# A change to a kernel

A Trainium2 kernel in raw Bass. Each change is traced through the code before it is run; then its result is given, and at the end why.

## The inputs

From the reference program:

~~~python
kernel_name = 'mk_seq_postln_d2_jaxref_r8_4bf7a7'
~~~

The reference program's inputs, by name, type and shape:

~~~text
L0_attn_x: float32 [4, 512, 128]
L0_attn_wq: float32 [1024, 128]
L0_attn_w_kv_down: float32 [64, 128]
L0_attn_w_k_up: float32 [1024, 64]
L0_attn_w_v_up: float32 [1024, 64]
L0_attn_wo: float32 [128, 1024]
L0_ffn_keys: float32 [16, 128]
L0_ffn_w1: float32 [16, 512, 128]
L0_ffn_b1: float32 [16, 512]
L0_ffn_w2: float32 [16, 128, 512]
L0_ffn_b2: float32 [16, 128]
L0_ffn_rw: float32 [16, 128]
L0_ffn_rb: float32 [16]
L1_attn_Wq: float32 [128, 128]
L1_attn_Wk: float32 [128, 128]
L1_attn_Wv: float32 [128, 128]
L1_ffn_wqkv: float32 [2, 128, 1536]
L1_ffn_q_scale: float32 [2, 64]
L1_ffn_k_scale: float32 [2, 64]
L1_ffn_wo: float32 [2, 512, 128]
L1_ffn_ln_g: float32 [2, 128]
L1_ffn_ln_b: float32 [2, 128]
L1_ffn_w1: float32 [2, 128, 682]
L1_ffn_b1: float32 [2, 682]
L1_ffn_w2: float32 [2, 341, 128]
L1_ffn_b2: float32 [2, 128]
~~~

## The kernel

This version passes the check below. Parts that the changes do not touch are left out, as marked.

~~~python
# ... lines 1 to 3 stand in the diff
from concourse import mybir
ALU = mybir.AluOpType
ACT = mybir.ActivationFunctionType
AX = mybir.AxisListType
F32 = mybir.dt.float32
BF16 = mybir.dt.bfloat16
F32R = mybir.dt.float32r
P = 128
NB = 4
S = 512
D = 128
TPB = S // P
NT = NB * TPB
EPS = 1e-5
# ... lines 18 to 24 left out
FB = FF // P
# ... lines 26 to 28 left out
QUADS = NH1 // 4
LAYERS = 2
NH2 = 8
HD2 = 64
# ... lines 33 to 35 left out
HID = 341
HB = 3
HROWS = [P, P, HID - 2 * P]
class Preloaded:
    def __init__(self, nc, ctx, io):
        self.loads = []
        def tile(name, shape, dt=F32):
            return ctx.enter_context(nc.sbuf_tensor("pre_" + name, shape, dt))
        def load(dst, src):
            self.loads.append((dst, src))
        self.w1 = tile("w1", [P, 2, FF + FB])
# ... lines 47 to 64 left out
        self.wqkv = [tile(f"wqkv{i}", [P, 3, INNER]) for i in range(LAYERS)]
        self.wo = [tile(f"wo{i}", [P, INNER // P, D]) for i in range(LAYERS)]
        self.base_c = tile("base_c", [P, TPB, 2, HD2])
        self.base_s = tile("base_s", [P, TPB, 2, HD2])
        self.qks = [tile(f"qks{i}", [P, 2, HD2]) for i in range(LAYERS)]
# ... lines 70 to 88 left out
def shift_halves(nc, keep, src, b, done):
    full = keep["xT_full"]
    nc.scalar.activation(full[0:64, b, 0:S], src[0:64, :], ACT.Copy)
    nc.scalar.activation(full[64:P, b, 1:S + 1], src[64:P, :], ACT.Copy).then_inc(done, 1)
class Norm:
    def __init__(self, nc, ctx, keep, ps, banks, ready, counts, prefix, shifted=False):
        def sb(name, shape):
            return ctx.enter_context(nc.sbuf_tensor(prefix + name, shape, F32))
        def sem(name):
            return nc.alloc_semaphore(prefix + name)
        self.nc, self.keep, self.ps, self.banks, self.ready, self.counts = nc, keep, ps, banks, ready, counts
        self.shifted = shifted
# ... lines 101 to 104 left out
        self.eps = sb("eps", [P, TPB])
        self.neg_half = sb("neg_half", [P, TPB])
# ... lines 107 to 111 left out
        self.norm_done = sem("norm_done")
        self.turn_mm = sem("turn_mm")
        self.turn_ev = sem("turn_ev")
    def pool(self, pool):
        nc = self.nc
        nc.gpsimd.memset(self.eps[:, :], EPS).then_inc(self.consts, 1)
        nc.gpsimd.memset(self.neg_half[:, :], -0.5).then_inc(self.consts, 1)
# ... lines 119 to 127 left out
    def vector(self, dve):
        nc, x = self.nc, self.keep["x"]
        def moments(b):
# ... lines 131 to 137 left out
        def normalise(b):
# ... lines 139 to 166 left out
def attention0(nc, ctx, io, keep):
    def sb(name, shape, dt=F32):
        return ctx.enter_context(nc.sbuf_tensor("a_" + name, shape, dt))
    def sem(name):
        return nc.alloc_semaphore("a_" + name)
    ps = keep["ps"]
    qk_ps = ps[:, 0, :]
    o_ps = ps[:, 6, :]
    m_ps = ps[:, 7, :]
# ... lines 176 to 195 left out
    prob = sb("prob", [P, 4, S])
# ... lines 197 to 199 left out
    ones = sb("ones", [P, P])
    x, xT, ident = keep["x"], keep["xT"], keep["ident"]
# ... lines 202 to 214 left out
    qkT_ev = sem("qkT_ev")
    s_mm = sem("s_mm")
    max_done = sem("max_done")
    exp_done = sem("exp_done")
    pT_mm = sem("pT_mm")
    pT_ev = [sem(f"pT_ev{j}") for j in range(2)]
    o_mm = sem("o_mm")
    o_ev = sem("o_ev")
# ... lines 223 to 226 left out
    y_mm = sem("y_mm")
    y_add = sem("y_add")
# ... lines 229 to 232 left out
    block = ctx.enter_context(nc.Block())
# ... lines 234 to 272 left out
        def rope_sum(n, w):
            pool.wait_ge(rope_mul, 2 * n + w + 1)
            wait_past(pool, qkT_mm, 2 * n + w - 1)
            nc.gpsimd.tensor_tensor(qk_r[:, w, :, :], qk_c[:, w, :, :], qk_s[:, w, :, :], ALU.add
                                    ).then_inc(rope_add, 1)
# ... lines 278 to 314 left out
        def copy_pT(n, p):
            act.wait_ge(pT_mm, NU * n + 2 * p + 2)
            nc.scalar.activation(probT[:, 1, 0:width(p)], ps[:, 5, 0:width(p)], ACT.Copy).then_inc(pT_ev[1], 1)
        def copy_o(n):
            act.wait_ge(o_mm, n + 1)
            wait_past(act, o_norm, n)
            nc.scalar.activation(o_sb[:, :], o_ps, ACT.Copy).then_inc(o_ev, 1)
# ... lines 322 to 366 left out
        def rowmax(n, b, p, j):
            u = 2 * p + j
            dve.wait_ge(s_mm, NU * n + u + 1)
            nc.vector.tensor_reduce(negmax[:, u:u + 1], score_ps(b, p, j)[:, 0:width(p)], AX.X, ALU.max,
                                    negate=True).then_inc(max_done, 1)
        def copy_pT(n, p):
            dve.wait_ge(pT_mm, NU * n + 2 * p + 1)
            nc.vector.tensor_copy(probT[:, 0, 0:width(p)], ps[:, 4, 0:width(p)]).then_inc(pT_ev[0], 1)
        def reciprocal(n, b):
            dve.wait_ge(exp_done, NU * (n + 1))
            wait_past(dve, r_wide, n)
            nc.vector.reciprocal(rden[:, :], den[:, b % 2, :]).then_inc(recip, 1)
        def normalise(n):
            dve.wait_ge(r_mm, n + 1)
            dve.wait_ge(o_ev, n + 1)
            wait_past(dve, y_mm, n)
            nc.vector.tensor_tensor(oT[:, :], m_ps, o_sb[:, :], ALU.mult).then_inc(o_norm, 1)
# ... lines 384 to 488 left out
        def spread(n):
            pe.wait_ge(r_wide, n + 1)
            wait_past(pe, y_add, n)
            for t in range(TPB):
                ins = nc.tensor.transpose(m_ps[:, t * P:(t + 1) * P], rden_x[:, t * P:(t + 1) * P], ident[:, :])
            ins.then_inc(r_mm, 1)
# ... lines 495 to 550 left out
    def sb(name, shape, dt=F32):
        return ctx.enter_context(nc.sbuf_tensor("m_" + name, shape, dt))
    def sem(name):
        return nc.alloc_semaphore("m_" + name)
    ps = keep["ps"]
    pre = keep["pre"]
    w1, w2, b2, iota = pre.w1, pre.w2, pre.b2, pre.iota
# ... lines 558 to 570 left out
    eps = sb("eps", [P, TPB])
    neg_half = sb("neg_half", [P, TPB])
    neg_one = sb("neg_one", [P, TPB])
    ones = sb("ones", [P, P])
# ... lines 575 to 591 left out
    hid = sb("hid", [P, 2, FB, S])
    hidp = sb("hidp", [P, 2, 2, FB, S], F32R)
    x, xT, ident = keep["x"], keep["xT"], keep["ident"]
# ... lines 595 to 604 left out
    norm_done = sem("norm_done")
# ... lines 606 to 630 left out
    gelu_done = sem("gelu_done")
# ... lines 632 to 638 left out
    block = ctx.enter_context(nc.Block())
# ... lines 640 to 654 left out
        def spread(e, k):
            sp.dma_start(gate_all[:, k, :], gates_d[bass.ds(e, 1), :].broadcast_to([P, NB * S])).then_inc(g_ld[k], 16)
# ... lines 657 to 994 left out
def attention1(nc, ctx, io, keep):
    def sb(name, shape, dt=F32):
        return ctx.enter_context(nc.sbuf_tensor("c_sb_" + name, shape, dt))
    def sem(name):
        return nc.alloc_semaphore("c_" + name)
    ps = keep["ps"]
    m_ps = ps[:, 7, :]
# ... lines 1002 to 1017 left out
    x, xT, ident = keep["x"], keep["xT"], keep["ident"]
# ... lines 1019 to 1021 left out
    v_mm = sem("v_mm")
    v_ev = sem("v_ev")
# ... lines 1024 to 1032 left out
    exp_done = sem("exp_done")
# ... lines 1034 to 1045 left out
    norm = Norm(nc, ctx, keep, ps, [0, 1, 2, 3], x_add, [QUADS * (b + 1) for b in range(NB)], "cn_", shifted=True)
    block = ctx.enter_context(nc.Block())
# ... lines 1048 to 1056 left out
        last = turn - 3
# ... lines 1058 to 1105 left out
        def copy_v(b):
            act.wait_ge(v_mm, b + 1)
            nc.scalar.activation(v_all[:, b * TPB:(b + 1) * TPB, :].rearrange("p t d -> p (t d)"), o_ps, ACT.Copy
                                 ).then_inc(v_ev, 1)
# ... lines 1110 to 1121 left out
        def copy_o(m):
            act.wait_ge(pv_mm, m + 1)
            if m:
                act.wait_ge(oT_mm, m)
            nc.scalar.activation(oT[:, :], o_ps, ACT.Copy).then_inc(oT_ev, 1)
# ... lines 1127 to 1245 left out
    def _(pe):
# ... lines 1247 to 1256 left out
        def project_v(b):
            if b:
                pe.wait_ge(v_ev, b)
# ... lines 1260 to 1264 left out
            ins.then_inc(v_mm, 1)
# ... lines 1266 to 1300 left out
        def sums(m, t):
            if t == 0:
# ... lines 1303 to 1305 left out
                pe.wait_ge(exp_done, NUNIT * (m + 1))
# ... lines 1307 to 1358 left out
                    sums(m - 1, r // 2)
        turn_o(NQ - 2)
        for t in range(TPB):
# ... lines 1362 to 1382 stand in the diff
    qk_raw = sb("qk_raw", [P, 2, INNER])
    sqr = sb("sqr", [P, 2 * INNER])
    ssq = sb("ssq", [P, 2 * NH2])
    ssqc = sb("ssqc", [P, 2 * NH2])
    rn = sb("rn", [P, TPB, 2 * NH2])
    neg_half = sb("neg_half", [P, 2 * NH2])
# ... lines 1389 to 1399 left out
    prob = sb("prob", [P, 2, 2, 2 * P])
    probT = sb("probT", [P, 2, 2, 2 * P])
    rden_x = sb("rden_x", [P, NH2, HD2])
    ones = sb("ones", [P, HD2])
    o_sb = sb("o_sb", [P, INNER])
    oT = sb("oT", [P, INNER])
    x, xs, ident = keep["x"], keep["xT_full"], keep["ident"]
    inited = sem("inited")
    tab_done = sem("tab_done")
    qk_mm = sem("qk_mm")
    v_mm = sem("v_mm")
    v_ev = sem("v_ev")
# ... lines 1412 to 1421 left out
    qkT_ev = sem("qkT_ev")
# ... lines 1423 to 1425 left out
    exp_done = sem("exp_done")
    pT_mm = sem("pT_mm")
    pT_ev = [sem(f"pT_ev{k}") for k in range(2)]
    o_mm = sem("o_mm")
    recip = sem("recip")
    o_ev = sem("o_ev")
    r_wide = sem("r_wide")
    r_mm = sem("r_mm")
# ... lines 1434 to 1454 stand in the diff
                ins = nc.gpsimd.tensor_tensor(
                    qk_s[:, :, :].rearrange("p w (g d) -> p w g d", d=HD2)[:, :, :, a:a + h],
                    raw[:, :, :, h - a:2 * h - a], tab(tab_s, t, a, a + h), ALU.mult)
            ins.then_inc(rope_mul, 1)
        def norms(n, t):
# ... lines 1460 to 1472 left out
        def widen(n):
            pool.wait_ge(recip, n + 1)
# ... lines 1475 to 1494 stand in the diff
            wait_past(act, c_mul, n)
            wait_past(act, sqr_done, n)
            nc.scalar.activation(qk_raw[:, :, :], ps[:, 0:2, :], ACT.Copy).then_inc(raw_done, 1)
        def squares(n):
            act.wait_ge(raw_done, n + 1)
            wait_past(act, ssq_sum, n)
            nc.scalar.activation(sqr[:, :], qk_raw[:, :, :].rearrange("p a n -> p (a n)"), ACT.Square
# ... lines 1502 to 1508 stand in the diff
                                 ).then_inc(qkT_ev, 1)
        def copy_kT(n, t):
            act.wait_ge(qkT_mm, 2 * n + 2)
            k4 = ps[:, 1, :].rearrange("p (a n) -> p a n", n=P)
            nc.scalar.activation(kT[:, t % 2, :, WIN:KEYS], k4, ACT.Copy).then_inc(qkT_ev, 1)
            nc.scalar.activation(kT[:, (t + 1) % 2, :, 0:WIN], k4[:, :, P - WIN:P], ACT.Copy).then_inc(qkT_ev, 1)
        def exps(n, t, k):
# ... lines 1516 to 1521 stand in the diff
                u = head(k, i)
                ins = nc.scalar.activation(prob[:, k % 2, i, WIN + c.start:2 * P],
                                           ps[:, 2 + k % 2, i * KEYS + c.start:(i + 1) * KEYS], ACT.Exp,
                                           bias=negmax[:, u:u + 1], scale=rn[:, t, u:u + 1], accum_out=den[:, t % 2, u:u + 1])
            ins.then_inc(exp_done, 1)
        def copy_pT(n, t, k):
            act.wait_ge(pT_mm, PAIRS * n + k + 1)
            c = slice(0 if t else P, 2 * P)
            nc.scalar.activation(probT[:, 1, :, c], ps[:, 5, :].rearrange("p (i c) -> p i c", i=2)[:, :, c],
                                 ACT.Copy).then_inc(pT_ev[1], 1)
        def copy_o(n):
# ... lines 1533 to 1547 stand in the diff
                copy_o(n - 1)
            copy_pT(n, t, 1)
            if n + 2 < NT:
                copy_qk(n + 2)
# ... lines 1552 to 1555 left out
            copy_pT(n, t, 3)
            if n + 1 < NT:
                copy_kT(n + 1, (t + 1) % TPB)
            if n + 2 < NT:
# ... lines 1560 to 1581 stand in the diff
                                    tab(tab_c, t, 0, HD2), ALU.mult).then_inc(c_mul, 1)
        def rope_sum(n):
            dve.wait_ge(rope_mul, n + 1)
            dve.wait_ge(c_mul, n + 1)
            wait_past(dve, qkT_mm, 2 * n)
            nc.vector.tensor_tensor(qk_r[:, :, :], qk_c[:, :, :], qk_s[:, :, :], ALU.add).then_inc(rope_add, 1)
        def squares(n):
# ... lines 1589 to 1594 left out
        def rowmax(n, t, k):
# ... lines 1596 to 1602 left out
            nc.vector.tensor_tensor(negmax[:, us], negraw[:, us], rn[:, t, us], ALU.mult).then_inc(max_done, 1)
        def copy_pT(n, t, k):
            dve.wait_ge(pT_mm, PAIRS * n + k + 1)
            c = slice(0 if t else P, 2 * P)
            nc.vector.tensor_copy(probT[:, 0, :, c], ps[:, 4, :].rearrange("p (i c) -> p i c", i=2)[:, :, c]
                                  ).then_inc(pT_ev[0], 1)
        def reciprocal(n, t):
            dve.wait_ge(exp_done, PAIRS * (n + 1))
            wait_past(dve, r_wide, n)
            nc.vector.reciprocal(rden[:, :], den[:, t % 2, :]).then_inc(recip, 1)
        def normalise(n):
            dve.wait_ge(r_mm, n + 1)
            dve.wait_ge(o_ev, n + 1)
            wait_past(dve, y_mm, n)
            nc.vector.tensor_tensor(oT[:, :], m_ps, o_sb[:, :], ALU.mult).then_inc(o_norm, 1)
# ... lines 1618 to 1628 stand in the diff
                squares(n + 1)
            copy_pT(n, t, 0)
            if n + 1 < NT:
                rope_sum(n + 1)
            rowmax(n, t, 2)
            rowmax(n, t, 3)
            if n:
                normalise(n - 1)
            copy_pT(n, t, 2)
            reciprocal(n, t)
            if n + 2 < NT:
# ... lines 1640 to 1663 stand in the diff
            src = k_n if w else qk_r[:, 0, :]
            for a in range(4):
                ins = nc.tensor.transpose(ps[:, w, a * P:(a + 1) * P], src[:, a * P:(a + 1) * P], ident[:, :])
            ins.then_inc(qkT_mm, 1)
        def scores(n, t, m):
# ... lines 1669 to 1674 stand in the diff
                                 wmask[:, 1 if t else 0, c][:, None, :].broadcast_to([P, 2, KEYS - c.start]),
                                 start=True, stop=False, skip_group_check=True)
# ... lines 1677 to 1685 left out
        def turn_p(n, t, k):
            pe.wait_ge(exp_done, PAIRS * n + k + 1)
            wait_past(pe, pT_ev[k % 2], 2 * n + k // 2)
# ... lines 1689 to 1693 left out
        def values(n, t, m):
            for j in range(2):
                pe.wait_ge(pT_ev[j], 2 * n + m + 1)
            if m == 0:
                wait_past(pe, o_ev, n)
                pe.wait_ge(v_ev, n + 1)
# ... lines 1700 to 1709 left out
        def spread(n):
            pe.wait_ge(r_wide, n + 1)
            pe.wait_ge(v_ev, min(n + 3, NT))
            wait_past(pe, y_add, n)
# ... lines 1714 to 1717 left out
        def output(n):
            pe.wait_ge(o_norm, n + 1)
            for a in range(4):
# ... lines 1721 to 1733 stand in the diff
            if n + 2 < NT:
                project_qk(n + 2, (t + 2) % TPB)
            turn_p(n, t, 0)
            turn_p(n, t, 1)
# ... lines 1738 to 1744 left out
            if n + 1 < NT:
                turn_qk(n + 1, 1)
            turn_p(n, t, 3)
            if n:
# ... lines 1749 to 1762 stand in the diff
    pre = keep["pre"]
    w1, w2, b1, lgb = pre.m_w1[layer], pre.m_w2[layer], pre.m_b1[layer], pre.m_lgb[layer]
    hT = sb("hT", [P, S])
# ... lines 1766 to 1769 left out
    eps = sb("eps", [P, TPB])
    neg_half = sb("neg_half", [P, TPB])
    hn = sb("hn", [P, TPB, D])
# ... lines 1773 to 1779 stand in the diff
    h_mm = sem("h_mm")
    stats_done = sem("stats_done")
# ... lines 1782 to 1784 left out
    hn_done = sem("hn_done")
    hn_mm = sem("hn_mm")
    hn_ev = sem("hn_ev")
    g_mm = sem("g_mm")
    a_mm = sem("a_mm")
    gelu_done = sem("gelu_done")
    hid_done = sem("hid_done")
    y_mm = sem("y_mm")
# ... lines 1793 to 1815 stand in the diff
            nc.scalar.activation(hT[64:P, 1:S], ps[64:P, 0, 0:S - 1], ACT.Copy).then_inc(x1_ev, 1)
        def copy_hn(b):
            act.wait_ge(hn_mm, b + 1)
            nc.scalar.activation(hnT[:, b % 2, :], ps[:, 2, :], ACT.Identity, scale=lgb[:, 0:1], bias=lgb[:, 1:2]
                                 ).then_inc(hn_ev, 1)
# ... lines 1821 to 1848 stand in the diff
                nc.vector.bn_stats(stats[:, b * TPB + t, :], ps[:, 1, t * P:(t + 1) * P]).then_inc(stats_done, 1)
            dve.wait_ge(stats_done, TPB * (b + 1))
# ... lines 1851 to 1853 left out
        def normalise(b):
# ... lines 1855 to 1857 left out
            for t in range(TPB):
                n = b * TPB + t
# ... lines 1860 to 1898 stand in the diff
        def turn_hn(b):
# ... lines 1900 to 1980 stand in the diff
            return ctx.enter_context(nc.sbuf_tensor("keep_" + name, shape, F32))
        def run(phase, *args):
            with nc.cleanup_on_exit(), ExitStack() as inner:
                phase(nc, inner, *args)
        ps = ctx.enter_context(nc.psum_tensor("ps", [P, 8, 512], F32))
        xT_full = tile("xT", [P, NB, S + 1])
        keep = dict(ps=ps, x=tile("x", [P, NT, D]), ident=tile("ident", [P, P]),
                    xT_full=xT_full, xT=xT_full[:, :, 1:S + 1], pre=Preloaded(nc, ctx, io))
        for phase in (attention0, experts0, attention1):
# ... lines 1990 to 1999 stand in the diff
    angle = np.arange(length, dtype=f32)[:, None] * inv[None, :].astype(f32)
    angle = np.concatenate([angle, angle], 1)
# ... lines 2002 to 2031 left out
def layouts(i):
# ... lines 2033 to 2057 left out
    b1 = np.zeros((LAYERS, 2, HB * P), np.float32)
# ... lines 2059 to 2063 left out
def kernel(**inputs):
# ... lines 2065 to 2070 left out
    io = {name: nc.dram_tensor(name, a.shape, mybir.dt.from_np(a.dtype), kind="ExternalInput").ap()
# ... lines 2072 to 2076 left out
~~~

## The check

Each version is built for the chip and then run in the instruction-level simulator with its race detector on. The run must end, and the outputs must be finite and agree with the reference within bounds. A version can fail by a data race, a semaphore race, a deadlock, NaN or inf, wrong values, a read of memory that it has not written, or a refusal by the build. The simulator fills memory that was never written with NaN and refuses most reads of bytes that still belong to an earlier tile.

## Change 1, to the kernel above

~~~diff
--- before.py
+++ after.py
@@ -1,3 +1,4 @@
+from collections import namedtuple
 from contextlib import ExitStack
 import numpy as np
 import concourse.bass as bass
@@ -1362,21 +1363,38 @@
             sums(NQ - 1, t)
         turn_o(NQ - 1)
         norm.tensor(pe)
-def local_attention(nc, ctx, io, keep, layer):
+class Tiles:
+    def __init__(self, nc, ctx):
+        self.nc, self.ctx, self.known = nc, ctx, {}
+    def tile(self, name, shape):
+        if name not in self.known:
+            self.known[name] = self.ctx.enter_context(self.nc.sbuf_tensor(name, shape, F32))
+        return self.known[name]
+Local = namedtuple("Local", "tables gpsimd scalar vector tensor qkT_ev exp_done pT_ev o_ev y_add")
+LocalPool = namedtuple("LocalPool", "clear start step")
+LocalScalar = namedtuple("LocalScalar", "start step last copy_qk squares copy_v copy_qT copy_kT")
+LocalVector = namedtuple("LocalVector", "clear start step last rope_c squares rope_sum")
+LocalTensor = namedtuple("LocalTensor", "start step last project_qk project_v turn_qk")
+Mlp = namedtuple("Mlp", "gpsimd scalar vector tensor x1_ev hn_ev hn_done gelu_done hid_done x2_ev f_norm_done")
+MlpPool = namedtuple("MlpPool", "clear deviation add_x3 final_deviation")
+MlpScalar = namedtuple("MlpScalar", "shift copy_hn batch last")
+MlpVector = namedtuple("MlpVector", "moments normalise batch last")
+MlpTensor = namedtuple("MlpTensor", "turn_x turn_h turn_hn up batch last")
+def local_attention(nc, keep, tiles, layer):
     def head(k, i):
         return 4 * (k // 2) + 2 * i + k % 2
     def keys(t):
         return slice(0 if t else WIN, KEYS)
-    def sb(name, shape, dt=F32):
-        return ctx.enter_context(nc.sbuf_tensor(f"l{layer}_sb_" + name, shape, dt))
+    def sb(name, shape):
+        return tiles.tile("l_sb_" + name, shape)
     def sem(name):
         return nc.alloc_semaphore(f"l{layer}_" + name)
     ps = keep["ps"]
     o_ps = ps[:, 6, :]
     m_ps = ps[:, 7, :]
     PAIRS = NH2 // 2
-    tab_c = sb("tab_c", [P, TPB, 2, HD2])
-    tab_s = sb("tab_s", [P, TPB, 2, HD2])
+    tab_c = sb(f"tab_c{layer}", [P, TPB, 2, HD2])
+    tab_s = sb(f"tab_s{layer}", [P, TPB, 2, HD2])
     pre = keep["pre"]
     wqkv, wo, qks = pre.wqkv[layer], pre.wo[layer], pre.qks[layer]
     base_c, base_s, wmask, identb = pre.base_c, pre.base_s, pre.wmask, pre.identb
@@ -1434,21 +1452,29 @@
     o_norm = sem("o_norm")
     y_mm = sem("y_mm")
     y_add = sem("y_add")
-    block = ctx.enter_context(nc.Block())
     def tab(tile, t, a, b):
         return tile[:, t, :, a:b][:, :, None, :].broadcast_to([P, 2, NH2, b - a])
-    def each_tile(eng, step):
-        for n in range(NT):
-            step(n, n % TPB)
-    @block.gpsimd
-    def _(pool):
-        nc.gpsimd.memset(neg_half[:, :], -0.5).then_inc(inited, 1)
-        nc.gpsimd.memset(prob[:, :, :, :], 0.0).then_inc(inited, 1)
-        nc.gpsimd.memset(ones[:, :], 1.0).then_inc(inited, 1)
-        pool.wait_ge(inited, 4)
+    def v_ps(n):
+        return m_ps if n else ps[:, 2, :]
+    def tables(eng):
+        h = HD2 // 2
+        eng.tensor_tensor(tab_c[:, :, :, :], base_c[:, :, :, :],
+                          qks[:, None, :, :].broadcast_to([P, TPB, 2, HD2]), ALU.mult).then_inc(tab_done, 1)
+        for a in (0, h):
+            eng.tensor_tensor(tab_s[:, :, :, a:a + h], base_s[:, :, :, a:a + h],
+                              qks[:, None, :, h - a:2 * h - a].broadcast_to([P, TPB, 2, h]), ALU.mult
+                              ).then_inc(tab_done, 1)
+    def gpsimd(pool):
+        def clear():
+            nc.gpsimd.memset(neg_half[:, :], -0.5).then_inc(inited, 1)
+            nc.gpsimd.memset(prob[:, :, :, :], 0.0).then_inc(inited, 1)
+            nc.gpsimd.memset(ones[:, :], 1.0).then_inc(inited, 1)
+            pool.wait_ge(inited, 4)
         h = HD2 // 2
         raw = qk_raw[:, :, :].rearrange("p w (g d) -> p w g d", d=HD2)
         def rope_s(n, t):
+            if n == 0:
+                pool.wait_ge(tab_done, 3)
             pool.wait_ge(raw_done, n + 1)
             wait_past(pool, rope_add, n)
             for a in (0, h):
@@ -1475,20 +1501,18 @@
             wait_past(pool, r_mm, n)
             nc.gpsimd.tensor_tensor(rden_x[:, :, :], rden[:, :, None].broadcast_to([P, NH2, HD2]),
                                     ones[:, None, :].broadcast_to([P, NH2, HD2]), ALU.mult).then_inc(r_wide, 1)
-        pool.wait_ge(tab_done, 3)
-        rope_s(0, 0)
-        norms(0, 0)
-        rope_s(1, 1)
-        def step(n, t):
+        def start():
+            rope_s(0, 0)
+            norms(0, 0)
+            rope_s(1, 1)
+        def step(n):
             if n + 1 < NT:
-                norms(n + 1, (t + 1) % TPB)
+                norms(n + 1, (n + 1) % TPB)
             widen(n)
             if n + 2 < NT:
-                rope_s(n + 2, (t + 2) % TPB)
-        each_tile(pool, step)
-    @block.scalar
-    def _(act):
-        act.wait_ge(inited, 4)
+                rope_s(n + 2, (n + 2) % TPB)
+        return LocalPool(clear, start, step)
+    def scalar(act):
         def copy_qk(n):
             act.wait_ge(qk_mm, n + 1)
             wait_past(act, rope_mul, n)
@@ -1502,7 +1526,7 @@
                                  ).then_inc(sqr_done, 1)
         def copy_v(n, t):
             act.wait_ge(v_mm, n + 1)
-            nc.scalar.activation(v[:, t, :], m_ps, ACT.Copy).then_inc(v_ev, 1)
+            nc.scalar.activation(v[:, t, :], v_ps(n), ACT.Copy).then_inc(v_ev, 1)
         def copy_qT(n, t):
             act.wait_ge(qkT_mm, 2 * n + 1)
             nc.scalar.activation(qT[:, t % 2, :, :], ps[:, 0, :].rearrange("p (a n) -> p a n", n=P), ACT.Copy
@@ -1516,6 +1540,8 @@
             c = keys(t)
             j = PAIRS * n + k
             act.wait_ge(max_done, j + 1)
+            if layer == 0 and n == 0 and k == 0:
+                act.wait_ge(inited, 4)
             if k == 0:
                 wait_past(act, recip, n - 1)
             for i in range(2):
@@ -1533,15 +1559,17 @@
             act.wait_ge(o_mm, n + 1)
             wait_past(act, o_norm, n)
             nc.scalar.activation(o_sb[:, :], o_ps, ACT.Copy).then_inc(o_ev, 1)
-        copy_qk(0)
-        squares(0)
-        copy_v(0, 0)
-        copy_qk(1)
-        copy_qT(0, 0)
-        copy_kT(0, 0)
-        squares(1)
-        copy_v(1, 1)
-        def step(n, t):
+        def start():
+            copy_qk(0)
+            squares(0)
+            copy_v(0, 0)
+            copy_qk(1)
+            copy_qT(0, 0)
+            copy_kT(0, 0)
+            squares(1)
+            copy_v(1, 1)
+        def step(n):
+            t = n % TPB
             exps(n, t, 0)
             exps(n, t, 1)
             if n:
@@ -1560,22 +1588,26 @@
                 squares(n + 2)
             if n + 2 < NT:
                 copy_v(n + 2, (t + 2) % TPB)
-        each_tile(act, step)
-        copy_o(NT - 1)
-    @block.vector
-    def _(dve):
-        nc.vector.memset(xs[64:P, :, 0:1], 0.0).then_inc(inited, 1)
-        dve.wait_ge(inited, 4)
-        h = HD2 // 2
-        nc.vector.tensor_tensor(tab_c[:, :, :, :], base_c[:, :, :, :],
-                                qks[:, None, :, :].broadcast_to([P, TPB, 2, HD2]), ALU.mult).then_inc(tab_done, 1)
-        for a in (0, h):
-            nc.vector.tensor_tensor(tab_s[:, :, :, a:a + h], base_s[:, :, :, a:a + h],
-                                    qks[:, None, :, h - a:2 * h - a].broadcast_to([P, TPB, 2, h]), ALU.mult
-                                    ).then_inc(tab_done, 1)
-        dve.wait_ge(tab_done, 3)
+        def last(mlp):
+            n, t = NT - 1, TPB - 1
+            exps(n, t, 0)
+            exps(n, t, 1)
+            copy_o(n - 1)
+            copy_pT(n, t, 1)
+            mlp.shift(0)
+            exps(n, t, 2)
+            exps(n, t, 3)
+            copy_pT(n, t, 3)
+            copy_o(n)
+            mlp.copy_hn(0)
+        return LocalScalar(start, step, last, copy_qk, squares, copy_v, copy_qT, copy_kT)
+    def vector(dve):
+        def clear():
+            nc.vector.memset(xs[64:P, :, 0:1], 0.0).then_inc(inited, 1)
         raw = qk_raw[:, :, :].rearrange("p w (g d) -> p w g d", d=HD2)
         def rope_c(n, t):
+            if n == 0:
+                dve.wait_ge(tab_done, 3)
             dve.wait_ge(raw_done, n + 1)
             wait_past(dve, rope_add, n)
             nc.vector.tensor_tensor(qk_c[:, :, :].rearrange("p w (g d) -> p w g d", d=HD2), raw,
@@ -1618,11 +1650,13 @@
         def add_y(n):
             dve.wait_ge(y_mm, n + 1)
             nc.vector.tensor_tensor(x[:, n, :], m_ps[:, 0:D], x[:, n, :], ALU.add).then_inc(y_add, 1)
-        rope_c(0, 0)
-        squares(0)
-        rope_sum(0)
-        rope_c(1, 1)
-        def step(n, t):
+        def start():
+            rope_c(0, 0)
+            squares(0)
+            rope_sum(0)
+            rope_c(1, 1)
+        def step(n):
+            t = n % TPB
             rowmax(n, t, 0)
             rowmax(n, t, 1)
             if n + 1 < NT:
@@ -1640,24 +1674,46 @@
                 rope_c(n + 2, (t + 2) % TPB)
             if n:
                 add_y(n - 1)
-        each_tile(dve, step)
-        normalise(NT - 1)
-        add_y(NT - 1)
-    @block.tensor
-    def _(pe):
-        pe.wait_ge(inited, 4)
+        def last(mlp):
+            n, t = NT - 1, TPB - 1
+            rowmax(n, t, 0)
+            rowmax(n, t, 1)
+            copy_pT(n, t, 0)
+            rowmax(n, t, 2)
+            rowmax(n, t, 3)
+            normalise(n - 1)
+            copy_pT(n, t, 2)
+            reciprocal(n, t)
+            mlp.moments(0)
+            add_y(n - 1)
+            mlp.normalise(0)
+            normalise(n)
+            add_y(n)
+        return LocalVector(clear, start, step, last, rope_c, squares, rope_sum)
+    def tensor(pe, ahead):
         def shifted(n, t):
             return xs[:, n // TPB, t * P:(t + 1) * P]
         def project_qk(n, t):
+            if n == 0 and ahead is None:
+                pe.wait_ge(inited, 4)
+            elif n == 0:
+                pe.wait_ge(ahead.x1_ev, 2 * NB)
+                pe.wait_ge(ahead.hn_done, NB)
+            if ahead is not None:
+                pe.wait_ge(ahead.x2_ev, n // TPB + 1)
             wait_past(pe, raw_done, n)
             wait_past(pe, qkT_ev, 3 * (n - 1))
             for w in range(2):
                 ins = nc.tensor.matmul(ps[:, w, :], shifted(n, t), wqkv[:, w, :], start=True, stop=True)
             ins.then_inc(qk_mm, 1)
         def project_v(n, t):
+            if n == 0 and ahead is not None:
+                pe.wait_ge(ahead.hn_ev, NB)
+            if n == 1 and ahead is not None:
+                pe.wait_ge(ahead.x2_ev, NB)
             wait_past(pe, y_add, n - 2)
             wait_past(pe, v_ev, n)
-            nc.tensor.matmul(m_ps, shifted(n, t), wqkv[:, 2, :], start=True, stop=True).then_inc(v_mm, 1)
+            nc.tensor.matmul(v_ps(n), shifted(n, t), wqkv[:, 2, :], start=True, stop=True).then_inc(v_mm, 1)
         def turn_qk(n, w):
             pe.wait_ge(raw_done, min(n + 2, NT))
             pe.wait_ge(qk_norm if w else rope_add, n + 1)
@@ -1669,6 +1725,11 @@
             c = keys(t)
             if m == 0:
                 pe.wait_ge(qkT_ev, 3 * n + 3)
+            if n == 0 and m == 0:
+                pe.wait_ge(v_ev, 1)
+                if ahead is not None:
+                    pe.wait_ge(ahead.gelu_done, HB * NB)
+                    pe.wait_ge(ahead.hid_done, HB * NB)
             wait_past(pe, exp_done, PAIRS * n + 2 * m)
             for j in range(2):
                 nc.tensor.matmul(ps[:, 2 + j, 0:2 * KEYS].rearrange("p (i c) -> p i c", i=2)[:, :, c], identb[:, :],
@@ -1721,13 +1782,15 @@
                 ins = nc.tensor.matmul(m_ps[:, 0:D], oT[:, a * P:(a + 1) * P], wo[:, a, :],
                                        start=(a == 0), stop=(a == 3))
             ins.then_inc(y_mm, 1)
-        project_qk(0, 0)
-        project_v(0, 0)
-        project_qk(1, 1)
-        project_v(1, 1)
-        turn_qk(0, 0)
-        turn_qk(0, 1)
-        def step(n, t):
+        def start():
+            project_qk(0, 0)
+            project_v(0, 0)
+            project_qk(1, 1)
+            project_v(1, 1)
+            turn_qk(0, 0)
+            turn_qk(0, 1)
+        def step(n):
+            t = n % TPB
             scores(n, t, 0)
             if n:
                 values(n - 1, (t - 1) % TPB, 1)
@@ -1749,14 +1812,32 @@
                 output(n - 1)
             if n + 2 < NT:
                 project_v(n + 2, (t + 2) % TPB)
-        each_tile(pe, step)
-        values(NT - 1, TPB - 1, 1)
-        spread(NT - 1)
-        output(NT - 1)
-def gated_mlp(nc, ctx, io, keep, layer):
+        def last(mlp):
+            n, t = NT - 1, TPB - 1
+            scores(n, t, 0)
+            values(n - 1, t - 1, 1)
+            mlp.turn_x(0)
+            turn_p(n, t, 0)
+            turn_p(n, t, 1)
+            scores(n, t, 1)
+            values(n, t, 0)
+            spread(n - 1)
+            mlp.turn_h(0)
+            turn_p(n, t, 2)
+            turn_p(n, t, 3)
+            output(n - 1)
+            values(n, t, 1)
+            spread(n)
+            mlp.turn_x(1)
+            mlp.turn_hn(0)
+            mlp.up(0, 0)
+            output(n)
+        return LocalTensor(start, step, last, project_qk, project_v, turn_qk)
+    return Local(tables, gpsimd, scalar, vector, tensor, qkT_ev, exp_done, pT_ev, o_ev, y_add)
+def gated_mlp(nc, keep, tiles, layer):
     onward = layer + 1 < LAYERS
-    def sb(name, shape, dt=F32):
-        return ctx.enter_context(nc.sbuf_tensor(f"g{layer}_sb_" + name, shape, dt))
+    def sb(name, shape):
+        return tiles.tile("g_sb_" + name, shape)
     def sem(name):
         return nc.alloc_semaphore(f"g{layer}_" + name)
     ps = keep["ps"]
@@ -1773,7 +1854,12 @@
     hnT = sb("hnT", [P, 2, S])
     gl = sb("gl", [P, 2, S])
     hid = sb("hid", [P, 2, HB, S])
-    x, xT, ident = keep["x"], keep["xT"], keep["ident"]
+    x, x3, ident = keep["x"], keep["x3"], keep["ident"]
+    LAST = NB - 1
+    f_stats = sb("f_stats", [P, NT, 6])
+    f_mv = sb("f_mv", [P, NT, 2])
+    f_var = sb("f_var", [P, NT])
+    f_rstd = sb("f_rstd", [P, NT])
     inited = sem("inited")
     x1_mm = sem("x1_mm")
     x1_ev = sem("x1_ev")
@@ -1793,23 +1879,41 @@
     y_add = sem("y_add")
     x2_mm = sem("x2_mm")
     x2_ev = sem("x2_ev")
-    block = ctx.enter_context(nc.Block())
-    @block.gpsimd
-    def _(pool):
-        nc.gpsimd.memset(eps[:, :], EPS).then_inc(inited, 1)
-        nc.gpsimd.memset(neg_half[:, :], -0.5).then_inc(inited, 1)
-        nc.gpsimd.memset(hT[:, 0:1], 0.0).then_inc(inited, 1)
-        nc.gpsimd.memset(hid[:, :, HB - 1, :], 1.0).then_inc(inited, 1)
-        pool.wait_ge(inited, 4)
-        for b in range(NB):
+    x3_add = sem("x3_add")
+    f_stats_done = sem("f_stats_done")
+    f_mv_done = sem("f_mv_done")
+    f_var_done = sem("f_var_done")
+    f_rstd_done = sem("f_rstd_done")
+    f_norm_done = sem("f_norm_done")
+    def y_ps(b, t):
+        if b == LAST and not onward:
+            return ps[:, (7, 0, 1, 2)[t], 0:P]
+        return ps[:, 7, t * P:(t + 1) * P]
+    def gpsimd(pool):
+        def clear():
+            nc.gpsimd.memset(eps[:, :], EPS).then_inc(inited, 1)
+            nc.gpsimd.memset(neg_half[:, :], -0.5).then_inc(inited, 1)
+            nc.gpsimd.memset(hT[:, 0:1], 0.0).then_inc(inited, 1)
+            nc.gpsimd.memset(hid[:, :, HB - 1, :], 1.0).then_inc(inited, 1)
+            pool.wait_ge(inited, 4)
+        def deviation(b):
             t = slice(b * TPB, (b + 1) * TPB)
             pool.wait_ge(mv_done, b + 1)
             nc.gpsimd.tensor_tensor(var[:, t], mv[:, t, 1], eps[:, :], ALU.add).then_inc(var_done, 1)
             pool.wait_ge(var_done, b + 1)
             nc.gpsimd.tensor_tensor(rstd[:, t], var[:, t], neg_half[:, :], ALU.pow).then_inc(rstd_done, 1)
-    @block.scalar
-    def _(act):
-        act.wait_ge(inited, 4)
+        def add_x3(b):
+            ts = slice(b * TPB, (b + 1) * TPB)
+            pool.wait_ge(x1_mm, b + 1)
+            nc.gpsimd.tensor_tensor(x[:, ts, :], x[:, ts, :], x3[:, ts, :], ALU.add).then_inc(x3_add, 1)
+        def final_deviation(b):
+            t = slice(b * TPB, (b + 1) * TPB)
+            pool.wait_ge(f_mv_done, b + 1)
+            nc.gpsimd.tensor_tensor(f_var[:, t], f_mv[:, t, 1], eps[:, :], ALU.add).then_inc(f_var_done, 1)
+            pool.wait_ge(f_var_done, b + 1)
+            nc.gpsimd.tensor_tensor(f_rstd[:, t], f_var[:, t], neg_half[:, :], ALU.pow).then_inc(f_rstd_done, 1)
+        return MlpPool(clear, deviation, add_x3, final_deviation)
+    def scalar(act):
         def shift(b):
             act.wait_ge(x1_mm, b + 1)
             nc.scalar.activation(hT[0:64, :], ps[0:64, 0, :], ACT.Copy).then_inc(x1_ev, 1)
@@ -1821,28 +1925,39 @@
         def copy_x2(b):
             act.wait_ge(x2_mm, b + 1)
             shift_halves(nc, keep, ps[:, 7, :], b, x2_ev)
-        shift(0)
-        copy_hn(0)
-        for b in range(NB):
+        def gelu(b, k):
+            r = HROWS[k]
+            n = b * HB + k
+            act.wait_ge(g_mm, n + 1)
+            if n >= 2:
+                act.wait_ge(hid_done, n - 1)
+            nc.scalar.activation(gl[0:r, n % 2, :], ps[0:r, 3 + n % 2, :], ACT.Gelu, bias=b1[0:r, 1, k:k + 1]
+                                 ).then_inc(gelu_done, 1)
+        def batch(b):
             if b + 1 < NB:
                 shift(b + 1)
             for k in range(HB):
-                r = HROWS[k]
-                n = b * HB + k
-                act.wait_ge(g_mm, n + 1)
-                if n >= 2:
-                    act.wait_ge(hid_done, n - 1)
-                nc.scalar.activation(gl[0:r, n % 2, :], ps[0:r, 3 + n % 2, :], ACT.Gelu, bias=b1[0:r, 1, k:k + 1]
-                                     ).then_inc(gelu_done, 1)
+                gelu(b, k)
             if b + 1 < NB:
                 copy_hn(b + 1)
             if onward and b:
                 copy_x2(b - 1)
-        if onward:
-            copy_x2(NB - 1)
-    @block.vector
-    def _(dve):
-        dve.wait_ge(inited, 4)
+        def last(local):
+            local.copy_qk(0)
+            local.squares(0)
+            gelu(LAST, 0)
+            local.copy_v(0, 0)
+            gelu(LAST, 1)
+            gelu(LAST, 2)
+            copy_x2(LAST - 1)
+            local.copy_qk(1)
+            local.copy_qT(0, 0)
+            copy_x2(LAST)
+            local.copy_kT(0, 0)
+            local.squares(1)
+            local.copy_v(1, 1)
+        return MlpScalar(shift, copy_hn, batch, last)
+    def vector(dve):
         def moments(b):
             dve.wait_ge(h_mm, b + 1)
             for t in range(TPB):
@@ -1860,39 +1975,92 @@
                 ins = nc.vector.tensor_scalar(hn[:, t, :], ps[:, 1, t * P:(t + 1) * P], mv[:, n, 0:1],
                                               rstd[:, n:n + 1], ALU.subtract, ALU.mult)
             ins.then_inc(hn_done, 1)
-        moments(0)
-        normalise(0)
-        for b in range(NB):
-            for k in range(HB):
-                r = HROWS[k]
-                n = b * HB + k
-                if b + 1 < NB and k == 1:
-                    moments(b + 1)
-                if b + 1 < NB and k == 2:
-                    normalise(b + 1)
-                dve.wait_ge(gelu_done, n + 1)
-                dve.wait_ge(a_mm, n + 1)
-                if k == 0 and b >= 2:
-                    dve.wait_ge(y_mm, b - 1)
-                nc.vector.scalar_tensor_tensor(hid[0:r, b % 2, k, :], ps[0:r, 5 + n % 2, :], b1[0:r, 0, k:k + 1],
-                                               gl[0:r, n % 2, :], ALU.add, ALU.mult).then_inc(hid_done, 1)
+        def gate(b, k):
+            r = HROWS[k]
+            n = b * HB + k
+            dve.wait_ge(gelu_done, n + 1)
+            dve.wait_ge(a_mm, n + 1)
+            if n == 0 and layer == 0:
+                dve.wait_ge(inited, 4)
+            if k == 0 and b >= 2:
+                dve.wait_ge(y_mm, b - 1)
+            nc.vector.scalar_tensor_tensor(hid[0:r, b % 2, k, :], ps[0:r, 5 + n % 2, :], b1[0:r, 0, k:k + 1],
+                                           gl[0:r, n % 2, :], ALU.add, ALU.mult).then_inc(hid_done, 1)
+        def add(b):
             dve.wait_ge(y_mm, b + 1)
+            if not onward:
+                dve.wait_ge(x3_add, b + 1)
             ts = slice(b * TPB, (b + 1) * TPB)
             nc.vector.tensor_tensor(x[:, ts, :], ps[:, 7, :].rearrange("p (t d) -> p t d", d=D), x[:, ts, :],
                                     ALU.add).then_inc(y_add, 1)
-    @block.tensor
-    def _(pe):
+        def final_moments(b):
+            for n in range(b * TPB, (b + 1) * TPB):
+                if b == LAST:
+                    dve.wait_ge(y_add, n - LAST * TPB + LAST + 1)
+                else:
+                    dve.wait_ge(y_add, b + 1)
+                nc.vector.bn_stats(f_stats[:, n, :], x[:, n, :]).then_inc(f_stats_done, 1)
+            dve.wait_ge(f_stats_done, TPB * (b + 1))
+            for n in range(b * TPB, (b + 1) * TPB):
+                ins = nc.vector.bn_aggr(f_mv[:, n, :], f_stats[:, n, :])
+            ins.then_inc(f_mv_done, 1)
+        def final_norm(b):
+            dve.wait_ge(f_rstd_done, b + 1)
+            for n in range(b * TPB, (b + 1) * TPB):
+                ins = nc.vector.tensor_scalar(x[:, n, :], x[:, n, :], f_mv[:, n, 0:1], f_rstd[:, n:n + 1],
+                                              ALU.subtract, ALU.mult)
+            ins.then_inc(f_norm_done, 1)
+        def add_tiles():
+            dve.wait_ge(x3_add, NB)
+            for t in range(TPB):
+                n = LAST * TPB + t
+                dve.wait_ge(y_mm, LAST + t + 1)
+                nc.vector.tensor_tensor(x[:, n, :], y_ps(LAST, t), x[:, n, :], ALU.add
+                                        ).then_inc(y_add, 1)
+        def batch(b):
+            gate(b, 0)
+            if not onward and b:
+                final_moments(b - 1)
+            if b + 1 < NB:
+                moments(b + 1)
+            gate(b, 1)
+            if b + 1 < NB:
+                normalise(b + 1)
+            gate(b, 2)
+            if not onward and b:
+                final_norm(b - 1)
+            if onward or b < LAST:
+                add(b)
+            else:
+                add_tiles()
+                final_moments(b)
+                final_norm(b)
+        def last(local):
+            local.rope_c(0, 0)
+            gate(LAST, 0)
+            local.squares(0)
+            gate(LAST, 1)
+            gate(LAST, 2)
+            local.rope_sum(0)
+            add(LAST)
+            local.rope_c(1, 1)
+        return MlpVector(moments, normalise, batch, last)
+    def tensor(pe, ahead):
         def turn(bank, src, done):
             for t in range(TPB):
                 ins = nc.tensor.transpose(ps[:, bank, t * P:(t + 1) * P], src(t), ident[:, :])
             ins.then_inc(done, 1)
         def turn_x(b):
+            pe.wait_ge(ahead.y_add, TPB * (b + 1))
             if b:
                 pe.wait_ge(x1_ev, 2 * b)
+            else:
+                pe.wait_ge(ahead.qkT_ev, 3 * NT)
             turn(0, lambda t: x[:, b * TPB + t, :], x1_mm)
         def turn_h(b):
             pe.wait_ge(x1_ev, 2 * (b + 1))
-            pe.wait_ge(inited, 3)
+            if layer == 0:
+                pe.wait_ge(inited, 3)
             if b:
                 pe.wait_ge(hn_done, b)
             turn(1, lambda t: hT[:, t * P:(t + 1) * P], h_mm)
@@ -1900,81 +2068,168 @@
             pe.wait_ge(hn_done, b + 1)
             if b:
                 pe.wait_ge(hn_ev, b)
+            else:
+                pe.wait_ge(ahead.exp_done, NH2 // 2 * NT)
             turn(2, lambda t: hn[:, t, :], hn_mm)
-        def up(b):
-            for k in range(HB):
-                if k == 1 and b + 1 < NB:
-                    turn_h(b + 1)
-                r = HROWS[k]
-                n = b * HB + k
-                if k == 0:
-                    pe.wait_ge(hn_ev, b + 1)
-                if n >= 2:
-                    pe.wait_ge(gelu_done, n - 1)
-                nc.tensor.matmul(ps[0:r, 3 + n % 2, :], w1[:, 1, k * P:k * P + r], hnT[:, b % 2, :],
-                                 start=True, stop=True).then_inc(g_mm, 1)
-                if n >= 2:
-                    pe.wait_ge(hid_done, n - 1)
-                nc.tensor.matmul(ps[0:r, 5 + n % 2, :], w1[:, 0, k * P:k * P + r], hnT[:, b % 2, :],
-                                 start=True, stop=True).then_inc(a_mm, 1)
+        def up(b, k):
+            r = HROWS[k]
+            n = b * HB + k
+            if k == 0:
+                pe.wait_ge(hn_ev, b + 1)
+            if n >= 2:
+                pe.wait_ge(gelu_done, n - 1)
+            else:
+                pe.wait_ge(ahead.exp_done, NH2 // 2 * NT)
+                pe.wait_ge(ahead.pT_ev[0], 2 * NT)
+            nc.tensor.matmul(ps[0:r, 3 + n % 2, :], w1[:, 1, k * P:k * P + r], hnT[:, b % 2, :],
+                             start=True, stop=True).then_inc(g_mm, 1)
+            if n >= 2:
+                pe.wait_ge(hid_done, n - 1)
+            else:
+                pe.wait_ge(ahead.pT_ev[1], 2 * NT)
+                pe.wait_ge(ahead.o_ev, NT)
+            nc.tensor.matmul(ps[0:r, 5 + n % 2, :], w1[:, 0, k * P:k * P + r], hnT[:, b % 2, :],
+                             start=True, stop=True).then_inc(a_mm, 1)
         def down(b):
             pe.wait_ge(hid_done, HB * (b + 1))
             if b:
                 pe.wait_ge(y_add, b)
                 if onward:
                     pe.wait_ge(x2_ev, b)
+            else:
+                pe.wait_ge(ahead.y_add, NT)
             for t in range(TPB):
                 for k in range(HB):
                     r = HROWS[k] + (k == HB - 1)
-                    ins = nc.tensor.matmul(ps[:, 7, t * P:(t + 1) * P], hid[0:r, b % 2, k, t * P:(t + 1) * P],
+                    ins = nc.tensor.matmul(y_ps(b, t), hid[0:r, b % 2, k, t * P:(t + 1) * P],
                                            w2[0:r, k, :], start=(k == 0), stop=(k == HB - 1))
+                if b == LAST and not onward and t + 1 < TPB:
+                    ins.then_inc(y_mm, 1)
             ins.then_inc(y_mm, 1)
         def turn_x2(b):
             pe.wait_ge(y_add, b + 1)
             turn(7, lambda t: x[:, b * TPB + t, :], x2_mm)
-        turn_x(0)
-        turn_h(0)
-        turn_hn(0)
-        for b in range(NB):
-            if b + 1 < NB:
+        def batch(b):
+            if b and b + 1 < NB:
                 turn_x(b + 1)
-            up(b)
+            for k in range(HB):
+                if k == 1 and b + 1 < NB:
+                    turn_h(b + 1)
+                if b or k:
+                    up(b, k)
             if onward and b:
                 turn_x2(b - 1)
             if b + 1 < NB:
                 turn_hn(b + 1)
             down(b)
-        if onward:
-            turn_x2(NB - 1)
+        def last(local):
+            local.project_qk(0, 0)
+            for k in range(HB):
+                up(LAST, k)
+            local.project_v(0, 0)
+            turn_x2(LAST - 1)
+            local.project_qk(1, 1)
+            down(LAST)
+            local.turn_qk(0, 0)
+            turn_x2(LAST)
+            local.turn_qk(0, 1)
+            local.project_v(1, 1)
+        return MlpTensor(turn_x, turn_h, turn_hn, up, batch, last)
+    return Mlp(gpsimd, scalar, vector, tensor, x1_ev, hn_ev, hn_done, gelu_done, hid_done, x2_ev, f_norm_done)
+def layers(nc, ctx, io, keep, out):
+    tiles = Tiles(nc, ctx)
+    locals_ = [local_attention(nc, keep, tiles, i) for i in range(LAYERS)]
+    mlps = [gated_mlp(nc, keep, tiles, i) for i in range(LAYERS)]
+    stored = nc.alloc_semaphore("f_stored")
+    block = ctx.enter_context(nc.Block())
+    @block.gpsimd
+    def _(pool):
+        local, mlp = [a.gpsimd(pool) for a in locals_], [a.gpsimd(pool) for a in mlps]
+        local[0].clear()
+        mlp[0].clear()
+        local[0].start()
+        for n in range(NT):
+            local[0].step(n)
+        mlp[0].deviation(0)
+        mlp[0].deviation(1)
+        locals_[1].tables(nc.gpsimd)
+        mlp[0].deviation(2)
+        mlp[0].deviation(3)
+        local[1].start()
+        for n in range(NT):
+            local[1].step(n)
+        mlp[1].deviation(0)
+        mlp[1].add_x3(0)
+        mlp[1].deviation(1)
+        mlp[1].add_x3(1)
+        for b in range(1, NB):
+            mlp[1].final_deviation(b - 1)
+            if b + 1 < NB:
+                mlp[1].deviation(b + 1)
+                mlp[1].add_x3(b + 1)
+        mlp[1].final_deviation(NB - 1)
+    @block.scalar
+    def _(act):
+        local, mlp = [a.scalar(act) for a in locals_], [a.scalar(act) for a in mlps]
+        local[0].start()
+        for n in range(NT - 1):
+            local[0].step(n)
+        local[0].last(mlp[0])
+        for b in range(NB - 1):
+            mlp[0].batch(b)
+        mlp[0].last(local[1])
+        for n in range(NT - 1):
+            local[1].step(n)
+        local[1].last(mlp[1])
+        for b in range(NB):
+            mlp[1].batch(b)
+    @block.vector
+    def _(dve):
+        local, mlp = [a.vector(dve) for a in locals_], [a.vector(dve) for a in mlps]
+        local[0].clear()
+        locals_[0].tables(nc.vector)
+        local[0].start()
+        for n in range(NT - 1):
+            local[0].step(n)
+        local[0].last(mlp[0])
+        for b in range(NB - 1):
+            mlp[0].batch(b)
+        mlp[0].last(local[1])
+        for n in range(NT - 1):
+            local[1].step(n)
+        local[1].last(mlp[1])
+        for b in range(NB):
+            mlp[1].batch(b)
+    @block.tensor
+    def _(pe):
+        local = [locals_[0].tensor(pe, None), locals_[1].tensor(pe, mlps[0])]
+        mlp = [mlps[i].tensor(pe, locals_[i]) for i in range(LAYERS)]
+        local[0].start()
+        for n in range(NT - 1):
+            local[0].step(n)
+        local[0].last(mlp[0])
+        for b in range(NB - 1):
+            mlp[0].batch(b)
+        mlp[0].last(local[1])
+        for n in range(NT - 1):
+            local[1].step(n)
+        local[1].last(mlp[1])
+        for b in range(NB):
+            mlp[1].batch(b)
+    @block.sync
+    def _(sp):
+        x = keep["x"]
+        for b in range(NB):
+            ts = slice(b * TPB, (b + 1) * TPB)
+            sp.wait_ge(mlps[1].f_norm_done, b + 1)
+            sp.dma_start(out[b].rearrange("(t p) d -> p t d", p=P), x[:, ts, :]).then_inc(stored, 16)
+        sp.wait_ge(stored, 16 * NB)
 def save_x(nc, ctx, keep):
     saved = nc.alloc_semaphore("x3_saved")
     block = ctx.enter_context(nc.Block())
     @block.vector
     def _(dve):
         nc.vector.tensor_copy(keep["x3"][:, :, :], keep["x"][:, :, :]).then_inc(saved, 1)
-def finish(nc, ctx, keep, out):
-    ps = keep["ps"]
-    summed = nc.alloc_semaphore("f_summed")
-    stored = nc.alloc_semaphore("f_stored")
-    norm = Norm(nc, ctx, keep, ps, [0, 1, 2, 3], summed, [1, 2, 3, 4], "fn_")
-    block = ctx.enter_context(nc.Block())
-    x, x3 = keep["x"], keep["x3"]
-    @block.gpsimd
-    def _(pool):
-        norm.pool(pool)
-    @block.vector
-    def _(dve):
-        for b in range(NB):
-            ts = slice(b * TPB, (b + 1) * TPB)
-            nc.vector.tensor_tensor(x[:, ts, :], x[:, ts, :], x3[:, ts, :], ALU.add).then_inc(summed, 1)
-        norm.vector(dve)
-    @block.sync
-    def _(sp):
-        for b in range(NB):
-            ts = slice(b * TPB, (b + 1) * TPB)
-            sp.wait_ge(norm.norm_done, b + 1)
-            sp.dma_start(out[b].rearrange("(t p) d -> p t d", p=P), x[:, ts, :]).then_inc(stored, 16)
-        sp.wait_ge(stored, 16 * NB)
 def program(nc, io, out):
     with ExitStack() as ctx:
         def tile(name, shape):
@@ -1990,10 +2245,7 @@
             run(phase, io, keep)
         keep["x3"] = tile("x3", [P, NT, D])
         run(save_x, keep)
-        for layer in range(LAYERS):
-            run(local_attention, io, keep, layer)
-            run(gated_mlp, io, keep, layer)
-        run(finish, keep, out)
+        run(layers, io, keep, out)
 def rotary(length, width):
     f32 = np.float32
     inv = f32(1.0) / f32(10000.0) ** (np.arange(0, width, 2, dtype=f32) / f32(width))
~~~

### Trace

1. Hunks in order.
 - Import of `namedtuple`; `Tiles` caches SBUF tensors by name. The record types list closures and semaphores.
 - `local_attention`: tiles shared by both layers except `tab_c{layer}`/`tab_s{layer}`. V for tile 0 goes to bank 2 through `v_ps`. Bodies split into `clear/start/step/last`; block-head waits on `inited` and `tab_done` are moved.
 - `gated_mlp`: shared tiles, new `f_*` tiles and semaphores, `x3_add`, `y_ps` in banks 7,0,1,2 for the last batch of layer 1, and waits on `ahead`.
 - `layers`: one block for all four phases, with stores on sync. `finish` is removed, and `program` runs `layers`.

2. Removed head waits, layer 0. ACT, DVE and PE used to wait `inited` 4. Now `project_qk(0)` waits `inited` 4 when `ahead is None`, and ACT's first op waits `qk_mm`. `prob` is guarded in `exps` by `inited` 4. Pool waits `inited` 4 itself (3 Pool + 1 DVE memset). The tables need only preloaded data, and `rope_c`/`rope_s` at n==0 wait `tab_done` 3. Closed.

3. Does layer 1 wait on an `inited` nobody raises? `project_qk` takes the `elif`; `exps`, `gate` and `turn_h` test `layer == 0`. Constants sit in shared tiles: column 0 of `xs` is untouched by `full[64:P, b, 1:S + 1]`, and row 85 of `hid` block 2 is outside `hid[0:85]`. No such wait in the printed lines.

4. `hT[:, 0:1]` memset against ACT `shift(0)`, which has lost its `inited` wait. Pool passes `pool.wait_ge(inited, 4)` of the MLP before `local[0].start()`. Then `rope_mul` leads to DVE `rope_sum`, the attention chain, `y_add` 4, PE `turn_x(0)` and `x1_mm`. Ordered.

5. `last` of local attention, n=15. PE `turn_x(0)` waits local `y_add` 4 (x tiles 0..3) and `qkT_ev` 48, which frees banks 0 and 1. `turn_h(0)` waits `x1_ev` 2; ACT does `shift(0)` after `copy_pT(15,1)`, whose `pT_mm` comes from `turn_p(1)`, ahead of `turn_h(0)`. DVE `moments(0)` follows `reciprocal(15)`, which needs `exp_done` 64, so scores(1) must run; PE has issued it before `turn_h`. `add_y(14)` needs `output(14)`, whose `o_norm` 15 comes from an earlier DVE op. `normalise(0)` needs Pool `deviation(0)` after `widen(15)`, which needs `recip` 16 and `r_mm` 15: both given.
 PE `spread(15)` needs `y_add` 15, given before `mlp.normalise(0)`. `turn_hn(0)` waits `hn_done` 1 and `exp_done` 64 (bank 2). ACT `copy_o(15)` precedes `copy_hn(0)`, and PE's `values(15,1)` precedes both. `up(0,0)` waits `pT_ev` 32/32 and `o_ev` 16: banks 3, 4, 5, 6 are free. `output(15)` needs `o_norm` 16, and DVE reaches it after `normalise(0)`. No cycle.

6. Can `shift(1)` overwrite `hT` while `turn_h(0)` reads? `shift` waits only `x1_mm` 2, but `turn_x(1)` is issued after `turn_h(0)`, and the Trainium skill's TensorE page has MATMULs complete in program order. Batch 1 issues `turn_x(2)` after `turn_h(1)`. Holds.

7. Batches of layer 0. `down(0)` waits local `y_add` 16. `down(1)` waits `y_add` 1 and `x2_ev` 1; `turn_x2(0)` is issued just before, and ACT's `copy_x2(0)` follows `copy_hn(2)`, whose `turn_hn(2)` precedes `down(1)`. Batch 2 is the same with 2.

8. `mlp[0].last`. PE `project_qk(0)`: `x1_ev` 8, `hn_done` 4, `x2_ev` 1; all come from batches 0..2. `up(3,0)` is n=9: 8 and 8. `up(3,2)` is n=11: `gelu_done` 10 and `hid_done` 10, so gelu(9) and gate(9) suffice. ACT has `gelu(3,0)` before `copy_v(0,0)`, so `project_v(0)` after `up(3,2)` is no cycle. DVE `rope_c(0)` before gate(9) needs `raw_done` 1 from ACT's `copy_qk(0)`, and the Pool tables precede deviation(2).
 `turn_x2(2)` needs `y_add` 3. `down(3)` needs `hid_done` 12 and `x2_ev` 3; ACT does `copy_x2(2)` before `copy_qk(1)`. `turn_qk(0,0)` needs `raw_done` 2 and `rope_add` 1; `rope_sum(0)` precedes `add(3)` on DVE. `turn_x2(3)` needs `y_add` 4, given by `add(3)`. ACT `copy_qT`, `copy_x2(3)`, `copy_kT` match the PE order. `project_v(1)` waits `x2_ev` 4 before bank 7.

9. Bank 2 and V. `project_v(0)` waits `hn_ev` 4, so `copy_hn(3)` has read it. `scores(0,·,0)` waits `v_ev` 1, and in layer 1 also `gelu_done` 12 and `hid_done` 12, freeing banks 3 to 6 before scores, `turn_p` and `values`.

10. Shared tiles across layers. `qk_raw` in layer 1 is written after `qk_mm`, which follows PE work that depended on layer 0's `y_add` 16. `hid` slot 0 in layer 1 is written after a later `a_mm`, past `down(2)`. Layer 1's `v` slot 0 was last read around n=13 of layer 0.

11. Does `add_x3` race on `x`? Pool waits `x1_mm` b+1, so `turn_x(b)` has read and local adds are in. DVE `add(b)` waits `x3_add` b+1. `x3` was written in the earlier `save_x` run.
 Pool order: dev0, x3(0), dev1, x3(1), fdev0, dev2, x3(2), fdev1, dev3, x3(3), fdev2, fdev3. DVE in batch 1 runs `final_moments(0)` before `normalise(2)`, so fdev0 is fed before dev2 is needed; batch 2 likewise with fdev1 and dev3. `add(1)` needs `x3_add` 2, already issued. No cycle.

12. Last batch of layer 1. `down(3)` waits `y_add` 3. Bank 0 was released by `x1_ev` 8 in `turn_h(3)`, bank 1 by `hn_done` 4 in `turn_hn(3)`, bank 2 by `hn_ev` 4 in `up(3,0)`. `y_mm` goes 4,5,6,7: three in the loop, one after; DVE waits `LAST + t + 1` = 4..7. DVE reads bank 7 while PE writes bank 0, so no collision. `final_moments(3)` waits `y_add` 4..7, matching 3+4 increments.

13. Final norm. `bn_aggr` waits `f_stats_done` 4(b+1). Pool waits `f_mv_done`, then `f_var_done`, with `eps` [P,4] against `f_mv[:, t, 1]` [P,4]. `final_norm` waits `f_rstd_done`. Stores wait `f_norm_done`, and the one wait on `stored` is the full 64. Pool operands are SBUF only.

14. Resources. Local tiles are about 60 KiB and MLP tiles about 26 KiB, alive together. The full SBUF sum cannot be formed, since FF and many preloads are left out; the experts phase already held `hid` and `hidp` at 12 KiB times FB beside the same preloads. Semaphores: roughly 31 and 27 per layer, about 116 of the 256 on the core, of which some are reserved. Record fields and constructor argument orders agree, and `run(layers, io, keep, out)` matches the signature. Left-out declarations may pass a dtype or use `ctx`; nothing printed does.

15. Weighing: no printed line breaks order. The riskiest access is the reuse of bank 7 by layer 1's `project_v(1)`, closed by `pe.wait_ge(ahead.x2_ev, NB)`; next come the split final outputs in banks 0 to 2, closed by `hn_ev`, `hn_done` and `x1_ev`. Remaining risk is an unseen line or SBUF space. The forecast is a pass.

Verdict before the run: it passes the check (chance of passing: 85 in 100).

### Result

The version passed the check.

## Why change 1 passed

A near version failed with a data race:

~~~text
PsumBankConflict: PSUM bank conflict (core 0): DVE READ(ps) and the earlier PE WRITE(ps) both use PSUM bank 7, partitions 0-31, and nothing orders them: the earlier instruction is PE instruction #7575 and engine DVE is only synchronized with PE instructions through #7566.
Prior Instruction I-15328 :  PE Matmult out=[dt.float32@ps_set+3968:[[4096, 128], [1, 128]]] in=[dt.float32@pre_m_w21_set+256:[[384, 86], [1, 128]], dt.float32@g_sb_hid_set+2944:[[3072, 86], [1, 128]]] start_tensor_calc=False stop_tensor_calc=True tile_size=(128, 128) tile_position=(0, 0)  update:S[g1_y_mm]++1
[cut]
~~~

From that version to this one:

~~~diff
--- before.py
+++ after.py
@@ -1886,4 +1886,8 @@
     f_rstd_done = sem("f_rstd_done")
     f_norm_done = sem("f_norm_done")
+    def y_ps(b, t):
+        if b == LAST and not onward:
+            return ps[:, (7, 0, 1, 2)[t], 0:P]
+        return ps[:, 7, t * P:(t + 1) * P]
     def gpsimd(pool):
         def clear():
@@ -2012,5 +2016,5 @@
                 n = LAST * TPB + t
                 dve.wait_ge(y_mm, LAST + t + 1)
-                nc.vector.tensor_tensor(x[:, n, :], ps[:, 7, t * P:(t + 1) * P], x[:, n, :], ALU.add
+                nc.vector.tensor_tensor(x[:, n, :], y_ps(LAST, t), x[:, n, :], ALU.add
                                         ).then_inc(y_add, 1)
         def batch(b):
@@ -2098,5 +2102,5 @@
                 for k in range(HB):
                     r = HROWS[k] + (k == HB - 1)
-                    ins = nc.tensor.matmul(ps[:, 7, t * P:(t + 1) * P], hid[0:r, b % 2, k, t * P:(t + 1) * P],
+                    ins = nc.tensor.matmul(y_ps(b, t), hid[0:r, b % 2, k, t * P:(t + 1) * P],
                                            w2[0:r, k, :], start=(k == 0), stop=(k == HB - 1))
                 if b == LAST and not onward and t + 1 < TPB:
~~~

The easiest place to break is the last batch of layer 1. There `down(3)` raises `y_mm` once per tile: `if b == LAST and not onward and t + 1 < TPB:` gives 4, 5 and 6, and the last increment gives 7. `add_tiles` starts reading at `dve.wait_ge(y_mm, LAST + t + 1)`, so DVE reads tile 0 while PE may still be writing tiles 1 to 3. `return ps[:, (7, 0, 1, 2)[t], 0:P]` puts each tile in its own bank, so each wait covers every write to the bank being read.

The near version kept all four tiles in bank 7. The blamed write starts at element 3968 = 7·512 + 384, which is tile 3, and updates `g1_y_mm`. DVE is synchronized through PE #7566. The nine instructions to #7575 are three matmuls for each of three tiles, so the read is likely tile 0 after `y_mm` 4. Disjoint columns did not help. The message applies the conflict by bank and partitions, and the Trainium skill's PSUM page states it by bank × quadrant.

The borrowed banks are free: `x1_ev` 8 is awaited in `turn_h(3)`, `hn_done` 4 in `turn_hn(3)` and `hn_ev` 4 in `up(3, 0)`. The kernel before the change raised `y_mm` only after all four tiles, which protected its reads of bank 7.

The trace in hindsight. The forecast was right. Step 12 decided it: increments 4 to 7, waits 4 to 7, the three bank releases, and "DVE reads bank 7 while PE writes bank 0, so no collision". Step 15 ranked the split outputs second, behind `project_v(1)` in bank 7.
Step 14 is off by a little: "roughly 31 and 27 per layer, about 116". The MLP's line count gives 19 + 6 = 25, so 2·31 + 2·25 = 112; some of those declarations are left out.
The same step's space figures rested partly on left-out shapes, and step 10's "around n=13" on left-out code. The result settles that the build found room and that the simulator met no race or deadlock on its run. It says nothing of the chip.

To carry over. When one completion increment over several matmuls is split into one per tile so that another engine can read early, check that no tile still to be written shares the read tile's PSUM bank and quadrants, and that every bank borrowed for this was released by its last reader.
